# A change to a kernel

A Trainium2 kernel in raw Bass for eight cores. Each change is traced through the code before it is run; then its result is given, and at the end why.

## The inputs

The reference program's inputs, by name, type and shape, before any split over the cores:

~~~text
L0_attn_hidden_states: float32 [8, 512, 128]
L0_attn_Wq: float32 [128, 128]
L0_attn_bq: float32 [128]
L0_attn_Wk: float32 [128, 128]
L0_attn_bk: float32 [128]
L0_attn_Wv: float32 [128, 128]
L0_attn_bv: float32 [128]
L0_attn_Wo: float32 [128, 128]
L0_attn_bo: float32 [128]
L0_attn_dist_emb: float32 [73, 8]
L0_ffn_Win: float32 [128, 64]
L0_ffn_bin_: float32 [64]
L0_ffn_W1: float32 [64, 16]
L0_ffn_b1: float32 [64, 16]
L0_ffn_W2: float32 [64, 16]
L0_ffn_b2: float32 [64]
L0_ffn_Wout: float32 [64, 128]
L0_ffn_bout: float32 [128]
~~~

## The kernel

This version passes the check below.

~~~python
from contextlib import ExitStack
import numpy as np
import concourse.bass as bass
from concourse import mybir
from concourse.bass_utils import run_bass_kernel_spmd
F32 = mybir.dt.float32
F16 = mybir.dt.float16
ALU = mybir.AluOpType
ACT = mybir.ActivationFunctionType
AX_X = mybir.AxisListType.X
NCORES = 8
L, H = 512, 128
NH, D = 16, 8
LEFT, RIGHT = 64, 8
NPOS = LEFT + RIGHT + 1
M, INNER = 64, 16
P = 128
LT = L // P
LN_EPS = 1e-5
SCALE = float(D) ** -0.5
VW = 16
GQ = 16
NPAIR = L // GQ
HG = NH // 2
CH = 64
NCH = L // CH
GC = CH // GQ
BQ = 32
NEXP = NCH * LT
J = 4
NBLK = L // J
CB = CH // J
PARTS = 4
MROW = 3 * 2 * D
RBEG = GQ + RIGHT
RTILE = P
KR, KL = 0, L - RBEG
KW = KL + L
KT0 = RTILE - RBEG
TW = KW - KT0
TL = L - RTILE
YOFF = P + LEFT - J
YL = YOFF + P
YROFF = -J
YR = P + J
YLEN = YL + YR
E_WQ, E_WK, E_ID, E_COL = 0, H, 2 * H, 3 * H
COL_BQ, COL_BK, COL_EL, COL_ER, COL_BIN, COL_B2, COL_BV = range(7)
NCOL = 7
E_M4 = E_COL + NCOL
E_M8 = E_M4 + J
E_TL, E_TR, E_LO, E_NLO = (E_M8 + HG + n for n in range(4))
E_END = E_M8 + HG + 4
L_WV, L_WO, L_WIN, L_WOUT = 0, H, 2 * H, 2 * H + M
L_ROW = L_WOUT + 2 * H
L_W1 = L_ROW + 2 * H
L_B1, L_W2 = L_W1 + INNER, L_W1 + 2 * INNER
L_END = L_W1 + 3 * INNER
Q_BANK, K_BANK = 0, 1
B0 = 3
O_BANK = 7
AHEAD = 7
VSTEP = AHEAD + LT + 1
SUMS, TURN, OUT = range(3)
def events():
    ev = []
    for lt in range(LT):
        done = VSTEP + 2 * LT * lt + LT
        ev += [(done + 1, SUMS, lt), (done + 2, TURN, lt), (done + 3, OUT, lt)]
    return ev
EVENTS = events()
NSTEP = EVENTS[-1][0] + 1
def row_chunk(k):
    if k == NPAIR - 1:
        return NCH - 1
    return k // GC - 1 if k % GC == 0 and GC <= k < NPAIR else None
def ring_banks(k):
    return [0, 1, 2] + ([O_BANK] if k <= VSTEP - 2 else []) + ([B0 + 2, B0 + 3] if k <= AHEAD - 2 else [])
def ring_plan():
    order = [2, 0, O_BANK, 1, B0 + 2, B0 + 3]
    user, plan = {}, {}
    for k in range(NPAIR):
        for who in [("max", 2 * k), ("max", 2 * k + 1)] + ([("row", row_chunk(k))] if row_chunk(k) is not None else []):
            bank = next(b for b in order if b in ring_banks(k))
            plan[who] = bank, user.get(bank)
            user[bank] = who
            order.remove(bank)
            order.append(bank)
    return plan, user
PLAN, _ = ring_plan()
def last_user(banks, before):
    return max(n for (what, n), (bank, _) in PLAN.items() if what == "max" and bank in banks and n < 2 * before)
def in_band(rt, first, n):
    lt = first // P
    if rt == lt:
        return True
    if rt < lt:
        return rt * P + P - 1 > first - LEFT
    return rt * P < first + n - 1 + RIGHT
def build(nc, x, early, late, toep_raw, out):
    q_d = [nc.dram_tensor(f"q_heads_{n}", [2, 4, 2, D, L], F16, kind="Internal").ap() for n in ("hi", "lo")]
    k_d = [nc.dram_tensor(f"keys_{n}", [2, 4, 2 * D, TW], F16, kind="Internal").ap() for n in ("hi", "lo")]
    with ExitStack() as ctx:
        def sb(name, shape, dt=F32):
            return ctx.enter_context(nc.sbuf_tensor(name, shape, dt))
        def pb(name, shape):
            return ctx.enter_context(nc.psum_tensor(name, shape, F32))
        def sem(name):
            return ctx.enter_context(nc.semaphore(name))
        base = sb("base", [P, LT, H])
        ew = sb("ew", [P, E_END])
        lw = sb("lw", [P, L_END])
        traw = sb("traw", [P, YLEN])
        toep = sb("toep", [P, YLEN], F16)
        tlow = sb("tlow", [P, YLEN], F16)
        colc = sb("colc", [P, 5])
        stats = sb("stats", [P, LT, 6])
        mv = sb("mv", [P, LT, 2])
        var = sb("var", [P, LT])
        std = sb("std", [P, LT])
        tmp = sb("tmp", [P, 3, LT])
        rstd = sb("rstd", [P, LT])
        warm = sb("warm", [P, 2])
        xn = sb("xn", [P, LT, H])
        xT = sb("xT", [P, L])
        qnh = sb("qnh", [P, L], F16)
        qnl = sb("qnl", [P, L], F16)
        kh = sb("kh", [P, KW], F16)
        kl = sb("kl", [P, TW], F16)
        bqc = sb("bqc", [P, NH, NBLK], F16)
        bq3 = sb("bq3", [P, NBLK, NH, J], F16)
        m4h = sb("m4h", [P, J], F16)
        qjh = sb("qjh", [P, J, NBLK], F16)
        qjl = sb("qjl", [P, J, NBLK], F16)
        ident16 = sb("ident16", [P, P], F16)
        sel = sb("sel", [P, 2, NH, PARTS, D], F16)
        bd = sb("bd", [P, NPAIR, GQ // J, HG, J], F16)
        kst = sb("kst", [P, 4, TW], F16)
        qbd = sb("qbd", [P, 4, 2, L], F16)
        vrow = sb("vrow", [P, LT, NH, VW])
        prob = sb("prob", [P, 2, LT, P // BQ, NH, BQ])
        osb = sb("osb", [P, L])
        rden = sb("rden", [P, NH])
        onorm = sb("onorm", [P, NH, D])
        oT = sb("oT", [P, P])
        mcol = sb("mcol", [P, NCH, 2, 2, GC // 2], F16)
        mrow = sb("mrow", [GC, 2, 2 * P], F16)
        rows = sb("rows", [P, H])
        s_in = sb("s_in", [P, L // 2])
        relu = sb("relu", [P, INNER, L // 2])
        gT = sb("gT", [P, L // 2])
        ps = pb("ps", [P, 8, L])
        ps_b, ps_o = ps[:, B0:B0 + 4], ps[:, O_BANK]
        ident = ew[:, E_ID:E_ID + P]
        def col(n):
            return ew[:, E_COL + n:E_COL + n + 1]
        d_x, d_early, d_late, d_toep = sem("d_x"), sem("d_early"), sem("d_late"), sem("d_toep")
        d_kst, d_qbd = sem("d_kst"), sem("d_qbd")
        d_q, d_k = ([sem(f"{n}_{x}") for x in ("hi", "lo")] for n in ("d_q", "d_k"))
        c_stats, c_var, c_rstd, c_col, c_xn = sem("c_stats"), sem("c_var"), sem("c_rstd"), sem("c_col"), sem("c_xn")
        t_full, c_xTa, c_xTd = sem("t_full"), sem("c_xTa"), sem("c_xTd")
        q_full, k_full, v_full, s_full, b_sel = sem("q_full"), sem("k_full"), sem("v_full"), sem("s_full"), sem("b_sel")
        c_qn, c_qnl, c_qjl, c_kh, c_kl, c_toep, c_toepl = (sem(n) for n in ("c_qn", "c_qnl", "c_qjl", "c_kh", "c_kl", "c_toep", "c_toepl"))
        c_sel, c_bqc, h_turn, c_id = sem("c_sel"), sem("c_bqc"), sem("h_turn"), sem("c_id")
        c_v, c_s, c_base, c_rows, c_m4 = sem("c_v"), sem("c_s"), sem("c_base"), sem("c_rows"), sem("c_m4")
        c_qj, c_bd, c_qbd0, c_kst0, c_po = sem("c_qj"), sem("c_bd"), sem("c_qbd0"), sem("c_kst0"), sem("c_po")
        c_bq0, c_bqp = sem("c_bq0"), sem("c_bqp")
        a_full, a_free, b_full, e_done = sem("a_full"), sem("a_free"), sem("b_full"), sem("e_done")
        p_done, o_free, s_rec = sem("p_done"), sem("o_free"), sem("s_rec")
        w_full, w_free, o_full, o_ev = sem("w_full"), sem("w_free"), sem("o_full"), sem("o_ev")
        r_full, g_step, d_out = sem("r_full"), sem("g_step"), sem("d_out")
        d_m = [sem("d_m0"), sem("d_m1")]
        NQDMA = 12
        NG = 10
        NBD = 5
        def load_diagonal(eng, a, x):
            for g in range(2):
                for r in range(2):
                    row = 64 * g + 2 * D * a + D * r
                    eng.dma_start(qbd[row:row + D, :, r], q_d[x][g, :, r].rearrange("s d q -> d s q")).then_inc(d_qbd, 16)
        def load_keys(eng, a, x):
            for g in range(2):
                row = 64 * g + 2 * D * a
                eng.dma_start(kst[row:row + 2 * D], k_d[x][g].rearrange("s r k -> r s k")).then_inc(d_kst, 16)
        def spread_head(op, h):
            return op(bd[:, :, :, h].rearrange("p u b j -> p (u b) j"), qnh[:].rearrange("p (b j) -> p b j", j=J), ew[:, E_M8 + h:E_M8 + h + 1], None, ALU.mult)
        with nc.Block() as block:
            @block.sync
            def _(sp):
                sp.dma_start(base[:], x.rearrange("(t p) f -> p t f", p=P)).then_inc(d_x, 16)
                sp.dma_start(traw[:], toep_raw).then_inc(d_toep, 16)
                sp.dma_start(lw[:], late).then_inc(d_late, 16)
                sp.wait_ge(c_qn, 1)
                sp.dma_start(q_d[0].rearrange("g s r d q -> (g s r d) q"), qnh[:]).then_inc(d_q[0], 16)
                sp.wait_ge(c_qnl, 1)
                sp.dma_start(q_d[1].rearrange("g s r d q -> (g s r d) q"), qnl[:]).then_inc(d_q[1], 16)
                sp.wait_ge(d_q[0], 16)
                sp.wait_ge(c_qbd0, 1)
                load_diagonal(sp, 0, 0)
                load_diagonal(sp, 1, 0)
                sp.wait_ge(d_q[1], 16)
                load_diagonal(sp, 2, 1)
                for c in range(NCH):
                    sp.wait_ge(w_free, c + 1)
                    for u in range(2):
                        dst = bass.AP(qbd, MROW * 8 * L + CH * c + 2 * GQ * u, [[64 * 8 * L, 2], [L, HG], [1, 2 * GQ]])
                        src = bass.AP(mrow, (u * 2 + c % 2) * 2 * P, [[2 * 4 * P, 2], [2 * GQ, HG], [1, 2 * GQ]])
                        sp.dma_start(dst, src).then_inc(d_m[c % 2], 16)
                for n in range(LT):
                    sp.wait_ge(o_ev, 3 * n + 3)
                    sp.dma_start(out[n * P:(n + 1) * P], base[:, n]).then_inc(d_out, 16)
                sp.wait_ge(d_out, 16 * LT)
            @block.gpsimd
            def _(pool):
                ones = float(np.array([0x3C003C00], np.uint32).view(np.float32)[0])
                nc.gpsimd.memset(kst[:].rearrange("p s k -> p (s k)").bitcast(F32), ones).then_inc(c_kst0, 1)
                nc.gpsimd.memset(sel[:].rearrange("p x h a d -> p (x h a d)").bitcast(F32), 0.0).then_inc(c_sel, 1)
                nc.gpsimd.memset(qbd[:].rearrange("p s r q -> p (s r q)").bitcast(F32), 0.0).then_inc(c_qbd0, 1)
                pool.wait_ge(d_early, 16)
                nc.gpsimd.tensor_copy(m4h[:], ew[:, E_M4:E_M4 + J]).then_inc(c_m4, 1)
                nc.gpsimd.tensor_copy(ident16[:], ident).then_inc(c_id, 1)
                pool.wait_ge(c_sel, 1)
                for x, a in ((0, 0), (0, 1), (1, 2)):
                    nc.gpsimd.tensor_copy(sel[:, x, :, a], ident.rearrange("p (h d) -> p h d", d=D)).then_inc(c_sel, 1)
                pool.wait_ge(d_late, 16)
                nc.gpsimd.tensor_tensor(rows[:], lw[:, L_ROW:L_ROW + H], lw[:, L_ROW + H:L_ROW + 2 * H], ALU.add).then_inc(c_rows, 1)
                pool.wait_ge(c_m4, 1)
                pool.wait_ge(c_bqc, 4)
                for n in range(1, NCH):
                    for first in (CB * n, CB * n + 8):
                        b = slice(first, first + 8)
                        shape = [P, 8, NH, J]
                        nc.gpsimd.tensor_tensor(bq3[:, b], bqc[:, :, b].rearrange("p h b -> p b h").unsqueeze(3).broadcast_to(shape),
                                                m4h[:].unsqueeze(1).unsqueeze(1).broadcast_to(shape), ALU.mult).then_inc(c_bqp, 1)
                w2 = lw[:, L_W2:L_W2 + INNER].unsqueeze(2).broadcast_to([P, INNER, L // 2])
                n = 0
                for first in (0, INNER // 2):
                    pool.wait_ge(r_full, first + INNER // 2)
                    half = relu[:, first:first + INNER // 2]
                    nc.gpsimd.tensor_tensor(half, half, w2[:, first:first + INNER // 2], ALU.mult).then_inc(g_step, 1)
                    n += 1
                    for m in (4, 2, 1):
                        pool.wait_ge(g_step, n)
                        nc.gpsimd.tensor_tensor(half[:, 0:m], half[:, 0:m], half[:, m:2 * m], ALU.add).then_inc(g_step, 1)
                        n += 1
                    if first == 0:
                        pool.wait_ge(g_step, n)
                        nc.gpsimd.tensor_scalar(relu[:, 0], relu[:, 0], 1.0, col(COL_B2), ALU.mult, ALU.add).then_inc(g_step, 1)
                        n += 1
                pool.wait_ge(g_step, n)
                nc.gpsimd.tensor_tensor(gT[:], relu[:, 0], relu[:, INNER // 2], ALU.add).then_inc(g_step, 1)
                pool.wait_ge(c_xn, LT)
                pool.wait_ge(c_rows, 1)
                nc.gpsimd.tensor_tensor(base[:], base[:], rows[:].unsqueeze(1).broadcast_to([P, LT, H]), ALU.add).then_inc(c_base, 1)
            @block.tensor
            def _(pe):
                def wait_bank(before):
                    if before:
                        what, n = before
                        pe.wait_ge(a_free if what == "max" else w_free, n + 1)
                def max_pair(p):
                    order = []
                    for n, s in enumerate((1, 0)):
                        bank, before = PLAN["max", 2 * p + n]
                        order.append((s, bank))
                        wait_bank(before)
                    if p % GC == 0 and p > 0:
                        pe.wait_ge(c_bqp, 2 * (p // GC))
                    c1 = min(L, GQ * p + RBEG)
                    for k0, k1, off in ((0, c1, KL), (c1, L, KR - RBEG)):
                        if k1 > k0:
                            for s, bank in order[::-1]:
                                rows64 = slice(64 * s, 64 * s + 64)
                                w = bd[rows64, p].rearrange("p b h j -> p (b h j)")
                                nc.tensor.matmul(ps[:, bank, k0:k1], w, kh[rows64, off + k0:off + k1], start=(k0 == 0), stop=True,
                                                 skip_group_check=True, tile_position=(64 * s, 0))
                    for s, bank in order:
                        for b in range(GQ // J):
                            q0 = GQ * p + J * b
                            k0 = max(0, q0 - LEFT)
                            y = k0 - q0 + YOFF
                            m = nc.tensor.matmul(ps[32 * b:32 * b + 32, bank, k0:c1], bq3[:, q0 // J, HG * s:HG * s + HG].rearrange("p h j -> p (h j)"),
                                                 toep[:, y:y + c1 - k0], start=False, stop=True, skip_group_check=True,
                                                 tile_position=(0, 32 * b))
                        m.then_inc(a_full, 1)
                n_turn = [0]
                def exp_unit(i):
                    c, rt = i // LT, i % LT
                    lt = c * CH // P
                    k0 = RTILE * (rt - 1) if rt > lt else TL + P * rt
                    y0 = YL + P * rt + YROFF if rt > lt else P * rt + YOFF
                    if i >= 2:
                        pe.wait_ge(e_done, i - 1)
                    if i == 1:
                        pe.wait_ge(a_free, last_user((B0 + 2, B0 + 3), NPAIR) + 1)
                    if rt == 0:
                        pe.wait_ge(d_m[c % 2], 16 * 2 * (c // 2 + 1))
                    q0, bank = CH * c, 2 * (i % 2)
                    blocks = [q for q in range(q0, q0 + CH, J) if in_band(rt, q, J)]
                    if not blocks:
                        for s in range(4):
                            for g in range(2):
                                rows64 = slice(64 * g, 64 * g + 64)
                                m = nc.tensor.matmul(ps_b[:, bank + g, 2 * CH * s:2 * CH * (s + 1)].rearrange("p (r q) -> p r q", r=2),
                                                     kst[rows64, s, k0:k0 + P], qbd[rows64, s, :, q0:q0 + CH],
                                                     start=(s == 0), stop=True, skip_group_check=True, tile_position=(64 * g, 0))
                    else:
                        banks = [ps_b[:, bank + n].rearrange("p (h q) -> p h q", q=BQ) for n in range(2)]
                        n_turn[0] += 1
                        for turn in range(2):
                            if turn:
                                pe.wait_ge(h_turn, n_turn[0])
                            for s in range(4):
                                for g in range(2):
                                    n = (g + turn) % 2
                                    rows64, h = slice(64 * g, 64 * g + 64), 8 * g + 2 * s
                                    m = nc.tensor.matmul(banks[n][:, h:h + 2], kst[rows64, s, k0:k0 + P], qbd[rows64, s, :, q0 + BQ * n:q0 + BQ * (n + 1)],
                                                         start=(turn == 0 and s == 0), stop=True, skip_group_check=True, tile_position=(64 * g, 0))
                            if not turn:
                                m.then_inc(h_turn, 1)
                            for q in blocks[turn * len(blocks) // 2:(turn + 1) * len(blocks) // 2]:
                                n, at = (q - q0) // BQ, q % BQ
                                m = nc.tensor.matmul(banks[n][:, :, at:at + J], toep[:, y0 - q:y0 - q + P], bq3[:, q // J],
                                                     start=False, stop=True, skip_group_check=True)
                    m.then_inc(b_full, 1)
                def values(lt, rt):
                    if rt == 0:
                        if lt:
                            pe.wait_ge(o_ev, 3 * lt)
                        else:
                            pe.wait_ge(a_free, last_user((O_BANK,), NPAIR) + 1)
                    pe.wait_ge(e_done, LT * (2 * lt + 1) + rt + 1)
                    for h in range(NH):
                        m = nc.tensor.matmul(ps_o[32 * (h % 4):32 * (h % 4) + VW, h // 4 * P:(h // 4 + 1) * P], vrow[:, rt, h],
                                             prob[:, lt % 2, rt, :, h], start=(rt == 0 and h < 4), stop=(rt == LT - 1),
                                             skip_group_check=True, tile_position=(0, 32 * (h % 4)))
                    m.then_inc(p_done, 1)
                def row(c):
                    bank, before = PLAN["row", c]
                    wait_bank(before)
                    pe.wait_ge(a_free, 2 * GC * (c + 1))
                    for n in range(2):
                        m = nc.tensor.matmul(ps[0:GC, bank, n * P:(n + 1) * P], mcol[:, c, n].rearrange("p s u -> p (s u)"), ident16[:],
                                             start=(n == 0), stop=True, skip_group_check=True)
                    m.then_inc(w_full, 1)
                def event(what, i):
                    if what == SUMS:
                        pe.wait_ge(o_free, i + 1)
                        for qd in range(4):
                            m = nc.tensor.transpose(ps_o[:, qd * P:(qd + 1) * P], osb[:, qd * P:(qd + 1) * P], ident)
                    if what == TURN:
                        pe.wait_ge(o_ev, 3 * i + 1)
                        m = nc.tensor.transpose(ps_o[:, 0:P], onorm[:].rearrange("p h d -> p (h d)"), ident)
                    if what == OUT:
                        pe.wait_ge(o_ev, 3 * i + 2)
                        pe.wait_ge(g_step, NG)
                        nc.tensor.matmul(ps_o[:, 0:P], oT[:], lw[:, L_WO:L_WO + H], start=True, stop=False)
                        o = L_WOUT + i // 2 * H
                        m = nc.tensor.matmul(ps_o[:, 0:P], gT[:, i % 2 * P:(i % 2 + 1) * P], lw[:, o:o + H], start=False, stop=True)
                    m.then_inc(o_full, 1)
                pe.wait_ge(d_early, 16)
                for n in range(LT):
                    pe.wait_ge(c_xn, n + 1)
                    nc.tensor.transpose(ps_b[:, n, 0:P], xn[:, n], ident).then_inc(t_full, 1)
                pe.wait_ge(c_xTa, 2)
                pe.wait_ge(c_xTd, 2)
                nc.tensor.matmul(ps[:, Q_BANK], ew[:, E_WQ:E_WQ + H], xT[:], start=True, stop=True).then_inc(q_full, 1)
                nc.tensor.matmul(ps[:, K_BANK], ew[:, E_WK:E_WK + H], xT[:], start=True, stop=True).then_inc(k_full, 1)
                pe.wait_ge(c_sel, 4)
                for x in range(2):
                    if x:
                        pe.wait_ge(c_qjl, 1)
                    else:
                        pe.wait_ge(c_qj, 1)
                    for h in range(NH):
                        for j in range(J):
                            o = h % 4 * NBLK
                            m = nc.tensor.matmul(ps_b[32 * j:32 * j + 32, h // 4, o:o + NBLK],
                                                 sel[:, x, h].rearrange("p a d -> p (a d)"), (qjl if x else qjh)[:, j],
                                                 start=(x == 0 and h % 4 == 0), stop=True, skip_group_check=True, tile_position=(0, 32 * j))
                m.then_inc(b_sel, 1)
                pe.wait_ge(d_late, 16)
                pe.wait_ge(c_po, 2)
                for h in range(2):
                    m = nc.tensor.matmul(ps_o[M * h:M * h + M, 0:L // 2], lw[:, L_WIN:L_WIN + M], xT[:, h * (L // 2):(h + 1) * (L // 2)],
                                         start=True, stop=True)
                m.then_inc(s_full, 1)
                pe.wait_ge(c_bd, 2)
                pe.wait_ge(c_kh, 2)
                pe.wait_ge(c_qjl, 1)
                pe.wait_ge(c_qnl, 1)
                pe.wait_ge(c_toepl, 2)
                pe.wait_ge(c_bq0, 1)
                pe.wait_ge(c_id, 1)
                for k in range(NSTEP):
                    if k == 1:
                        pe.wait_ge(c_bq0, 2)
                        pe.wait_ge(c_s, 1)
                        pe.wait_ge(c_kl, 2)
                    if k == 2:
                        pe.wait_ge(c_bqc, 4)
                    if k < NPAIR:
                        max_pair(k)
                        if row_chunk(k) is not None:
                            row(row_chunk(k))
                    if k == 2:
                        for n in range(LT):
                            m = nc.tensor.matmul(ps_b[:, 0, n * P:(n + 1) * P], xT[:, n * P:(n + 1) * P], lw[:, L_WV:L_WV + H],
                                                 start=(n == 0), stop=True, skip_group_check=True)
                        m.then_inc(v_full, 1)
                    i = k - AHEAD
                    if i == 0:
                        pe.wait_ge(d_kst, 16 * 6)
                        pe.wait_ge(d_qbd, 16 * NQDMA)
                        pe.wait_ge(c_v, 1)
                        pe.wait_ge(c_po, 1)
                    if 0 <= i < NEXP:
                        exp_unit(i)
                    i -= LT + 1
                    if 0 <= i < NEXP and i % (2 * LT) < LT:
                        values(i // (2 * LT), i % (2 * LT))
                    for step, what, i in EVENTS:
                        if step == k:
                            event(what, i)
            @block.vector
            def _(dve):
                def row(c):
                    dve.wait_ge(w_full, c + 1)
                    if c >= 2:
                        dve.wait_ge(d_m[c % 2], 16 * 2 * (c // 2))
                    src = ps[0:GC, PLAN["row", c][0], 0:2 * P]
                    nc.vector.tensor_copy(mrow[:, c % 2].rearrange("m (h x j) -> m x h j", h=HG, j=J),
                                          src.rearrange("m (x h j) -> m x h j", h=HG, j=J)).then_inc(w_free, 1)
                def event(what, i):
                    dve.wait_ge(o_full, 3 * i + 1 + what)
                    if what == SUMS:
                        sums = ps_o.rearrange("p (h i) -> p h i", h=NH)
                        nc.vector.reciprocal(rden[:], sums[:, :, D]).then_inc(s_rec, 1)
                        dve.wait_ge(s_rec, i + 1)
                        nc.vector.tensor_tensor(onorm[:], sums[:, :, 0:D], rden[:].unsqueeze(2).broadcast_to([P, NH, D]), ALU.mult).then_inc(o_ev, 1)
                    if what == TURN:
                        nc.vector.tensor_scalar(oT[:], ps_o[:, 0:P], col(COL_BV), None, ALU.add).then_inc(o_ev, 1)
                    if what == OUT:
                        dve.wait_ge(c_base, 1)
                        nc.vector.tensor_tensor(base[:, i], base[:, i], ps_o[:, 0:P], ALU.add).then_inc(o_ev, 1)
                nc.vector.memset(vrow[:, :, :, D:VW], 1.0).then_inc(c_po, 1)
                nc.vector.memset(ps_o, 0.0).then_inc(c_po, 1)
                dve.wait_ge(d_early, 16)
                for n, e in enumerate((E_TL, E_TR)):
                    nc.vector.tensor_scalar(colc[:, n:n + 1], ew[:, e:e + 1], ew[:, E_NLO:E_NLO + 1], None, ALU.mult).then_inc(c_col, 1)
                nc.vector.scalar_tensor_tensor(out=colc[:, 2:3], in0=col(COL_ER), scalar=col(COL_EL), in1=col(COL_BK),
                                               op0=ALU.subtract, op1=ALU.add).then_inc(c_col, 1)
                dve.wait_ge(d_x, 16)
                for n in range(LT):
                    m = nc.vector.bn_stats(stats[:, n], base[:, n])
                m.then_inc(c_stats, 1)
                dve.wait_ge(c_stats, 1)
                for n in range(LT):
                    m = nc.vector.bn_aggr(mv[:, n], stats[:, n])
                m.then_inc(c_stats, 1)
                dve.wait_ge(c_stats, 2)
                nc.vector.tensor_scalar(var[:], mv[:, :, 1], LN_EPS, None, ALU.add).then_inc(c_var, 1)
                dve.wait_ge(c_var, 2)
                nc.vector.reciprocal(tmp[:, 0], std[:]).then_inc(c_rstd, 1)
                dve.wait_ge(c_rstd, 1)
                nc.vector.scalar_tensor_tensor(out=tmp[:, 1], in0=tmp[:, 0], scalar=-0.5, in1=tmp[:, 0], op0=ALU.mult, op1=ALU.mult).then_inc(c_rstd, 1)
                dve.wait_ge(c_rstd, 2)
                nc.vector.tensor_tensor(tmp[:, 2], tmp[:, 1], var[:], ALU.mult).then_inc(c_rstd, 1)
                dve.wait_ge(c_rstd, 3)
                nc.vector.scalar_tensor_tensor(out=rstd[:], in0=tmp[:, 2], scalar=1.5, in1=tmp[:, 0], op0=ALU.add, op1=ALU.mult).then_inc(c_rstd, 1)
                dve.wait_ge(c_rstd, 4)
                for n in range(LT):
                    nc.vector.tensor_scalar(xn[:, n], base[:, n], mv[:, n, 0:1], rstd[:, n:n + 1], ALU.subtract, ALU.mult).then_inc(c_xn, 1)
                for n in (1, 3):
                    dve.wait_ge(t_full, n + 1)
                    nc.vector.tensor_copy(xT[:, n * P:(n + 1) * P], ps_b[:, n, 0:P]).then_inc(c_xTd, 1)
                dve.wait_ge(c_toep, 2)
                for y0, y1, e in ((0, YL, E_TL), (YL, YLEN, E_TR)):
                    nc.vector.scalar_tensor_tensor(out=toep[:, y0:y1], in0=traw[:, y0:y1], scalar=ew[:, e:e + 1],
                                                   in1=tlow[:, y0:y1], op0=ALU.subtract, op1=ALU.subtract).then_inc(c_toepl, 1)
                dve.wait_ge(c_qn, 1)
                for h in range(NBD):
                    m = spread_head(nc.vector.tensor_scalar, h)
                m.then_inc(c_bd, 1)
                dve.wait_ge(c_qj, 1)
                nc.vector.scalar_tensor_tensor(out=qjl[:], in0=ps[:, Q_BANK].rearrange("p (b j) -> p j b", j=J), scalar=col(COL_BQ), in1=qjh[:],
                                               op0=ALU.add, op1=ALU.subtract).then_inc(c_qjl, 1)
                nc.vector.scalar_tensor_tensor(out=qnl[:], in0=ps[:, Q_BANK], scalar=col(COL_BQ), in1=qnh[:], op0=ALU.add, op1=ALU.subtract).then_inc(c_qnl, 1)
                dve.wait_ge(c_kh, 2)
                nc.vector.scalar_tensor_tensor(out=kl[:, 0:TL], in0=ps[:, K_BANK, RTILE:L], scalar=colc[:, 2:3], in1=kh[:, KT0:KL],
                                               op0=ALU.add, op1=ALU.subtract).then_inc(c_kl, 1)
                dve.wait_ge(b_sel, 1)
                dve.wait_ge(c_m4, 1)
                for u in range(GC):
                    shape = [P, GQ // J, NH, J]
                    b = slice(u * GQ // J, (u + 1) * GQ // J)
                    m = nc.vector.tensor_tensor(bq3[:, b], ps_b.rearrange("p n (h b) -> p b (n h)", h=4)[:, b].unsqueeze(3).broadcast_to(shape),
                                                m4h[:].unsqueeze(1).unsqueeze(1).broadcast_to(shape), ALU.mult)
                    if u == 0:
                        m.then_inc(c_bq0, 1)
                        nc.vector.scalar_tensor_tensor(out=kl[:, TL:TW], in0=ps[:, K_BANK], scalar=col(COL_BK), in1=kh[:, KL:KW],
                                                       op0=ALU.add, op1=ALU.subtract).then_inc(c_kl, 1)
                m.then_inc(c_bq0, 1)
                for k in range(NSTEP):
                    if k < NPAIR:
                        for n, s in enumerate((1, 0)):
                            dve.wait_ge(a_full, 2 * k + n + 1)
                            u = k % GC
                            nc.vector.tensor_reduce(mcol[:, k // GC, u % 2, s, u // 2:u // 2 + 1], ps[:, PLAN["max", 2 * k + n][0]], AX_X, ALU.max,
                                                    negate=True).then_inc(a_free, 1)
                            if row_chunk(k) is not None and n == (k == NPAIR - 1):
                                row(row_chunk(k))
                    for step, what, i in EVENTS:
                        if step == k:
                            event(what, i)
            @block.scalar
            def _(act):
                act.dma_start(ew[:], early).then_inc(d_early, 16)
                act.wait_ge(d_early, 16)
                nc.scalar.activation(warm[:, 0:1], ew[:, E_ID:E_ID + 1], ACT.Sqrt)
                act.wait_ge(c_var, 1)
                nc.scalar.activation(std[:], var[:], ACT.Sqrt).then_inc(c_var, 1)
                nc.scalar.activation(warm[:, 1:2], ew[:, E_ID:E_ID + 1], ACT.Exp)
                act.wait_ge(d_toep, 16)
                act.wait_ge(c_col, 2)
                lo = ew[:, E_LO:E_LO + 1]
                nc.scalar.activation(tlow[:, 0:YL], traw[:, 0:YL], ACT.Identity, bias=colc[:, 0:1], scale=lo).then_inc(c_toep, 1)
                nc.scalar.activation(tlow[:, YL:YLEN], traw[:, YL:YLEN], ACT.Identity, bias=colc[:, 1:2], scale=lo).then_inc(c_toep, 1)
                for n in (0, 2):
                    act.wait_ge(t_full, n + 1)
                    nc.scalar.copy(xT[:, n * P:(n + 1) * P], ps_b[:, n, 0:P]).then_inc(c_xTa, 1)
                act.wait_ge(q_full, 1)
                nc.scalar.activation(qnh[:], ps[:, Q_BANK], ACT.Identity, bias=col(COL_BQ), scale=1.0).then_inc(c_qn, 1)
                nc.scalar.activation(qjh[:], ps[:, Q_BANK].rearrange("p (b j) -> p j b", j=J), ACT.Identity, bias=col(COL_BQ), scale=1.0).then_inc(c_qj, 1)
                act.wait_ge(k_full, 1)
                act.wait_ge(c_col, 3)
                nc.scalar.activation(kh[:, KL:KW], ps[:, K_BANK], ACT.Identity, bias=col(COL_BK), scale=1.0).then_inc(c_kh, 1)
                nc.scalar.activation(kh[:, KR:KL], ps[:, K_BANK, RBEG:L], ACT.Identity, bias=colc[:, 2:3], scale=1.0).then_inc(c_kh, 1)
                act.wait_ge(c_kh, 2)
                act.dma_start(k_d[0].rearrange("g s r k -> (g s r) k"), kh[:, KT0:KW]).then_inc(d_k[0], 16)
                act.wait_ge(c_qn, 1)
                for h in range(NBD, HG):
                    m = nc.scalar.activation(bd[:, :, :, h].rearrange("p u b j -> p (u b) j"), qnh[:].rearrange("p (b j) -> p b j", j=J),
                                             ACT.Copy, scale=ew[:, E_M8 + h:E_M8 + h + 1])
                m.then_inc(c_bd, 1)
                act.wait_ge(s_full, 1)
                nc.scalar.activation(s_in[:], ps_o[:, 0:L // 2], ACT.Identity, bias=col(COL_BIN), scale=1.0).then_inc(c_s, 1)
                act.wait_ge(c_kl, 2)
                act.dma_start(k_d[1].rearrange("g s r k -> (g s r) k"), kl[:]).then_inc(d_k[1], 16)
                act.wait_ge(c_bq0, 2)
                for n in range(4):
                    nc.scalar.copy(bqc[:, 4 * n:4 * n + 4].rearrange("p h b -> p (h b)"), ps_b[:, n]).then_inc(c_bqc, 1)
                act.wait_ge(d_k[0], 16)
                act.wait_ge(c_kst0, 1)
                load_keys(act, 0, 0)
                load_keys(act, 2, 0)
                act.wait_ge(v_full, 1)
                nc.scalar.copy(vrow[:, :, :, 0:D], ps_b[:, 0].rearrange("p (n h d) -> p n h d", n=LT, h=NH)).then_inc(c_v, 1)
                act.wait_ge(d_k[1], 16)
                load_keys(act, 1, 1)
                def mlp_relu(k):
                    nc.scalar.activation(relu[:, k], s_in[:], ACT.Relu, bias=lw[:, L_B1 + k:L_B1 + k + 1],
                                         scale=lw[:, L_W1 + k:L_W1 + k + 1]).then_inc(r_full, 1)
                act.wait_ge(c_s, 1)
                act.wait_ge(d_late, 16)
                for k in range(INNER // 2):
                    mlp_relu(k)
                def take_sums(lt):
                    act.wait_ge(p_done, LT * (lt + 1))
                    if lt:
                        act.wait_ge(o_full, 3 * lt - 2)
                    nc.scalar.copy(osb[:], ps_o).then_inc(o_free, 1)
                for i in range(NEXP):
                    c, rt = i // LT, i % LT
                    lt = c * CH // P
                    act.wait_ge(b_full, i + 1)
                    if lt >= 2:
                        act.wait_ge(p_done, LT * (lt - 2) + rt + 1)
                    q = c % 2 * 2
                    dst = prob[:, lt % 2, rt, q:q + 2]
                    src = ps_b[:, 2 * (i % 2):2 * (i % 2) + 2].rearrange("p n m -> p (n m)")
                    if any(in_band(rt, first, J) for first in range(c * CH, c * CH + CH, J)):
                        dst, src = dst.rearrange("p n h q -> p (n h q)"), src
                    else:
                        dst, src = dst.rearrange("p n h q -> p h n q"), src.rearrange("p (h n q) -> p h n q", n=2, q=BQ)
                    nc.scalar.activation(dst, src, ACT.Exp, scale=SCALE).then_inc(e_done, 1)
                    if i < INNER // 2:
                        mlp_relu(INNER // 2 + i)
                    if i % (2 * LT) == 1 and i > 1:
                        take_sums(i // (2 * LT) - 1)
                take_sums(LT - 1)
def lay_out(a):
    def f(name):
        return np.asarray(a[name])
    emb = f("L0_attn_dist_emb")
    p = np.arange(P)
    part = p // D % PARTS
    low = (part == 1).astype(np.float32)
    early = np.concatenate([
        f("L0_attn_Wq").T, f("L0_attn_Wk").T, np.eye(P, dtype=np.float32),
        f("L0_attn_bq")[:, None], f("L0_attn_bk")[:, None], emb[0][p % D][:, None], emb[NPOS - 1][p % D][:, None],
        f("L0_ffn_bin_")[p % M][:, None], f("L0_ffn_b2")[p % M][:, None],
        f("L0_attn_bv")[:, None], (p[:, None] // 32 == np.arange(J)).astype(np.float32),
        (p[:, None] // D % HG == np.arange(HG)).astype(np.float32),
        np.where(part < 3, emb[0][p % D], 0)[:, None], np.where(part < 3, emb[NPOS - 1][p % D], 0)[:, None],
        low[:, None], -low[:, None]], axis=1)
    wout = np.zeros((P, 2, H), np.float32)
    for h in range(2):
        wout[M * h:M * h + M, h] = f("L0_ffn_Wout")
    rows = [np.broadcast_to(f(n)[None], (P, H)) for n in ("L0_attn_bo", "L0_ffn_bout")]
    inner = [np.concatenate([f(n)] * 2, axis=0) for n in ("L0_ffn_W1", "L0_ffn_b1", "L0_ffn_W2")]
    late = np.concatenate([f("L0_attn_Wv").T, f("L0_attn_Wo").T, f("L0_ffn_Win"), wout.reshape(P, 2 * H), *rows, *inner], axis=1)
    y = np.concatenate([np.arange(YL) - YOFF, np.arange(YR) - YROFF])
    at = np.clip(y[None] - (p // 32)[:, None], -LEFT, RIGHT) + LEFT
    raw = np.where(part[:, None] < 3, emb[at, (p % D)[:, None]], 0).astype(np.float32)
    return {n: np.ascontiguousarray(v) for n, v in (("early", early), ("late", late), ("toep_raw", raw))}
def build_program():
    nc = bass.Bass("TRN2", target_bir_lowering=False)
    shapes = (("x", [L, H]), ("early", [P, E_END]), ("late", [P, L_END]), ("toep_raw", [P, YLEN]))
    ins = [nc.dram_tensor(n, s, F32, kind="ExternalInput").ap() for n, s in shapes]
    build(nc, *ins, nc.dram_tensor("out", [L, H], F32, kind="ExternalOutput").ap())
    return nc
def kernel(**inputs):
    hidden = np.asarray(inputs["L0_attn_hidden_states"])
    weights = lay_out(inputs)
    per_core = [{"x": np.ascontiguousarray(hidden[c]), **weights} for c in range(NCORES)]
    r = run_bass_kernel_spmd(build_program(), per_core, core_ids=list(range(NCORES)))
    return np.stack([r.results[c]["out"] for c in range(NCORES)])
~~~

## The check

Each version is built for the chip and then run in the instruction-level simulator with its race detector on. The run must end, and the outputs must be finite and agree with the reference within bounds. A version can fail by a data race, a semaphore race, a deadlock, NaN or inf, wrong values, a read of memory that it has not written, or a refusal by the build. The simulator fills memory that was never written with NaN and refuses most reads of bytes that still belong to an earlier tile.

## Change 1, to the kernel above

~~~diff
--- before.py
+++ after.py
@@ -166,7 +166,7 @@
         c_qj, c_bd, c_qbd0, c_kst0, c_po = sem("c_qj"), sem("c_bd"), sem("c_qbd0"), sem("c_kst0"), sem("c_po")
         c_bq0, c_bqp = sem("c_bq0"), sem("c_bqp")
         a_full, a_free, b_full, e_done = sem("a_full"), sem("a_free"), sem("b_full"), sem("e_done")
-        p_done, o_free, s_rec = sem("p_done"), sem("o_free"), sem("s_rec")
+        p_done, o_free, o_half, s_rec = sem("p_done"), sem("o_free"), sem("o_half"), sem("s_rec")
         w_full, w_free, o_full, o_ev = sem("w_full"), sem("w_free"), sem("o_full"), sem("o_ev")
         r_full, g_step, d_out = sem("r_full"), sem("g_step"), sem("d_out")
         d_m = [sem("d_m0"), sem("d_m1")]
@@ -207,7 +207,7 @@
                         src = bass.AP(mrow, (u * 2 + c % 2) * 2 * P, [[2 * 4 * P, 2], [2 * GQ, HG], [1, 2 * GQ]])
                         sp.dma_start(dst, src).then_inc(d_m[c % 2], 16)
                 for n in range(LT):
-                    sp.wait_ge(o_ev, 3 * n + 3)
+                    sp.wait_ge(o_ev, 3 * max(n, 1) + 3)
                     sp.dma_start(out[n * P:(n + 1) * P], base[:, n]).then_inc(d_out, 16)
                 sp.wait_ge(d_out, 16 * LT)
             @block.gpsimd
@@ -232,6 +232,9 @@
                         shape = [P, 8, NH, J]
                         nc.gpsimd.tensor_tensor(bq3[:, b], bqc[:, :, b].rearrange("p h b -> p b h").unsqueeze(3).broadcast_to(shape),
                                                 m4h[:].unsqueeze(1).unsqueeze(1).broadcast_to(shape), ALU.mult).then_inc(c_bqp, 1)
+                pool.wait_ge(c_xn, LT)
+                pool.wait_ge(c_rows, 1)
+                nc.gpsimd.tensor_tensor(base[:], base[:], rows[:].unsqueeze(1).broadcast_to([P, LT, H]), ALU.add).then_inc(c_base, 1)
                 w2 = lw[:, L_W2:L_W2 + INNER].unsqueeze(2).broadcast_to([P, INNER, L // 2])
                 n = 0
                 for first in (0, INNER // 2):
@@ -249,9 +252,6 @@
                         n += 1
                 pool.wait_ge(g_step, n)
                 nc.gpsimd.tensor_tensor(gT[:], relu[:, 0], relu[:, INNER // 2], ALU.add).then_inc(g_step, 1)
-                pool.wait_ge(c_xn, LT)
-                pool.wait_ge(c_rows, 1)
-                nc.gpsimd.tensor_tensor(base[:], base[:], rows[:].unsqueeze(1).broadcast_to([P, LT, H]), ALU.add).then_inc(c_base, 1)
             @block.tensor
             def _(pe):
                 def wait_bank(before):
@@ -347,16 +347,23 @@
                     if what == SUMS:
                         pe.wait_ge(o_free, i + 1)
                         for qd in range(4):
+                            if i == LT - 1 and qd == 2:
+                                pe.wait_ge(o_half, 1)
                             m = nc.tensor.transpose(ps_o[:, qd * P:(qd + 1) * P], osb[:, qd * P:(qd + 1) * P], ident)
                     if what == TURN:
                         pe.wait_ge(o_ev, 3 * i + 1)
                         m = nc.tensor.transpose(ps_o[:, 0:P], onorm[:].rearrange("p h d -> p (h d)"), ident)
                     if what == OUT:
+                        if i:
+                            pe.wait_ge(g_step, NG)
+                            pe.wait_ge(o_ev, 3 * i + 2)
+                            for n in ((0, 1) if i == 1 else (i,)):
+                                o = L_WOUT + n // 2 * H
+                                nc.tensor.matmul(ps_o[:, n % 2 * P:(n % 2 + 1) * P], gT[:, n % 2 * P:(n % 2 + 1) * P], lw[:, o:o + H],
+                                                 start=(n != 1), stop=(n == 0), skip_group_check=True)
                         pe.wait_ge(o_ev, 3 * i + 2)
-                        pe.wait_ge(g_step, NG)
-                        nc.tensor.matmul(ps_o[:, 0:P], oT[:], lw[:, L_WO:L_WO + H], start=True, stop=False)
-                        o = L_WOUT + i // 2 * H
-                        m = nc.tensor.matmul(ps_o[:, 0:P], gT[:, i % 2 * P:(i % 2 + 1) * P], lw[:, o:o + H], start=False, stop=True)
+                        m = nc.tensor.matmul(ps_o[:, i % 2 * P:(i % 2 + 1) * P], oT[:], lw[:, L_WO:L_WO + H], start=(i == 0), stop=True,
+                                             skip_group_check=True)
                     m.then_inc(o_full, 1)
                 pe.wait_ge(d_early, 16)
                 for n in range(LT):
@@ -401,7 +408,7 @@
                         pe.wait_ge(c_bqc, 4)
                     if k < NPAIR:
                         max_pair(k)
-                        if row_chunk(k) is not None:
+                        if row_chunk(k) is not None and k < NPAIR - 1:
                             row(row_chunk(k))
                     if k == 2:
                         for n in range(LT):
@@ -419,6 +426,8 @@
                     i -= LT + 1
                     if 0 <= i < NEXP and i % (2 * LT) < LT:
                         values(i // (2 * LT), i % (2 * LT))
+                    if k == NPAIR - 1:
+                        row(NCH - 1)
                     for step, what, i in EVENTS:
                         if step == k:
                             event(what, i)
@@ -432,6 +441,10 @@
                     nc.vector.tensor_copy(mrow[:, c % 2].rearrange("m (h x j) -> m x h j", h=HG, j=J),
                                           src.rearrange("m (x h j) -> m x h j", h=HG, j=J)).then_inc(w_free, 1)
                 def event(what, i):
+                    if what == SUMS and i == LT - 1:
+                        dve.wait_ge(p_done, LT * LT)
+                        dve.wait_ge(o_full, 3 * i)
+                        nc.vector.tensor_copy(osb[:, L // 2:L], ps_o[:, L // 2:L]).then_inc(o_half, 1)
                     dve.wait_ge(o_full, 3 * i + 1 + what)
                     if what == SUMS:
                         sums = ps_o.rearrange("p (h i) -> p h i", h=NH)
@@ -441,8 +454,11 @@
                     if what == TURN:
                         nc.vector.tensor_scalar(oT[:], ps_o[:, 0:P], col(COL_BV), None, ALU.add).then_inc(o_ev, 1)
                     if what == OUT:
-                        dve.wait_ge(c_base, 1)
-                        nc.vector.tensor_tensor(base[:, i], base[:, i], ps_o[:, 0:P], ALU.add).then_inc(o_ev, 1)
+                        if i == 0:
+                            dve.wait_ge(c_base, 1)
+                        n = 0 if i == 1 else i
+                        tiles, sums = base[:, n:i + 1], ps_o[:, n % 2 * P:(i % 2 + 1) * P].rearrange("p (t f) -> p t f", f=P)
+                        nc.vector.tensor_tensor(tiles, tiles, sums, ALU.add).then_inc(o_ev, 1)
                 nc.vector.memset(vrow[:, :, :, D:VW], 1.0).then_inc(c_po, 1)
                 nc.vector.memset(ps_o, 0.0).then_inc(c_po, 1)
                 dve.wait_ge(d_early, 16)
@@ -569,7 +585,8 @@
                     act.wait_ge(p_done, LT * (lt + 1))
                     if lt:
                         act.wait_ge(o_full, 3 * lt - 2)
-                    nc.scalar.copy(osb[:], ps_o).then_inc(o_free, 1)
+                    half = L if lt < LT - 1 else L // 2
+                    nc.scalar.copy(osb[:, 0:half], ps_o[:, 0:half]).then_inc(o_free, 1)
                 for i in range(NEXP):
                     c, rt = i // LT, i % LT
                     lt = c * CH // P
~~~

### Trace

**Step 1. The hunks, in order.**
- Semaphores: `o_half` is added beside `o_free`.
- SP output loop: `sp.wait_ge(o_ev, 3 * max(n, 1) + 3)` alters the wait for tile 0 of `base`.
- Pool: the `base` plus `rows` add (`c_base`) moves ahead of the MLP tail, with its two waits.
- PE `SUMS`: for `i == LT - 1`, `qd == 2`, a wait on `o_half`.
- PE `OUT`: tile 0 gets only the `oT` product; trip 1 does the `gT` products of tiles 0 and 1. Column blocks `i % 2` of `ps_o` (bank 7) are used, with new start flags.
- PE step loop: `row(NCH - 1)` moves behind `exp_unit` and `values` at k = 31.
- DVE `SUMS`, i = 3: copies `ps_o[:, 256:512]` into `osb`, increments `o_half`.
- DVE `OUT`: `c_base` is waited for once; trip 1 adds two tiles.
- ACT `take_sums(3)`: copies only columns 0:256.

**Step 2. The Pool move.** Does `base` change while someone still reads it? `pool.wait_ge(c_xn, LT)` needs all four `xn` instructions, the last DVE readers of raw `base`. `c_rows` covers `rows`. The next Pool waits concern `r_full`, which ACT raises without needing `c_base`. `g_step` still counts 1+3+1+1+3+1 = 10 = `NG`. Closed.

**Step 3. OUT for i = 0.** PE waits `o_ev >= 2` and runs `oT` into columns 0:128 with `start=(i == 0)`, so True. DVE waits `o_full >= 3`, then `c_base`; n = 0, tiles `base[:, 0:1]`, sums `ps_o[:, 0:128]`. Tile 0 lacks its MLP part at this point. `o_ev` becomes 3.

**Step 4. OUT for i = 1.** PE waits `g_step >= 10` and `o_ev >= 5`. For n = 0: columns 0:128, start True, which clears the bank's bits on all four quadrants. For n = 1: columns 128:256, start False; those bits are clear, so it overwrites, as the Trainium skill's PSUM page states for a matmul without `first_mm`. Then `oT` into columns 128:256 with start False: the bits are set, so it adds. DVE takes n = 0, `base[:, 0:2]` and `ps_o[:, 0:256]` shaped [128, 2, 128]. Tile 0 receives its MLP part, tile 1 both. The values are right.

The same-engine read of `base[:, 0]` after OUT 0 wrote it needs an order. It has one: `values(1, 0)` waits `o_ev >= 3`, then come `p_done`, `o_free` and `o_full` 4, and DVE waits for each later `o_full`. Closed by that chain.

**Step 5. OUT for i = 2 and 3.** For i = 2, n = 2: columns 0:128, weights `L_WOUT + H`, start True; `oT` then adds at 0:128; DVE adds `base[:, 2:3]`. For i = 3: columns 128:256, start True, `oT` adds there; DVE reads `ps_o[:, 128:256]`. Earlier readers of those columns are covered by `o_ev >= 3i + 2`. SP waits 6, 6, 9, 12, so tile 0 leaves only after its second add. Closed.

**Step 6. The moved row.** Can PE block at k = 31 before `row(7)`? `exp_unit(24)` has c = 6, rt = 0: it waits `d_m[0] >= 128`, which needs rows 0, 2, 4, 6; row 6 was issued at k = 28. `values(2, 3)` waits `e_done >= 24`, which is exp unit 23, fed earlier. DVE reaches row 7 after both reduces of k = 31, whose matmuls come before. Chunk 7's first exp unit is i = 28 at k = 35, after `row(7)`. The row's ring bank is among 0, 1, 2 since k is past `VSTEP - 2`, so banks 3 to 6 are untouched. No cycle.

**Step 7. Deadlock in the split copy.** DVE waits `p_done >= 16` and `o_full >= 9`; values(3, 3) gives the first at k = 39, OUT 2 the second at k = 35. DVE does not wait on PE's `SUMS` 3 before its copy, and PE's `o_half` wait needs only that copy. No cycle. The old contents of `osb[:, 256:512]` were read by the transposes of SUMS 2, which finished by `o_full` 7. Right half written by DVE, left by ACT, with PE reading blocks 2 and 3 after `o_half`: SBUF is ordered.

**Step 8. The same split seen from bank 7.** Which two engines can be in that bank together? ACT: `act.wait_ge(p_done, LT * (lt + 1))`, so 16, and `o_full >= 7`, then it reads `ps_o[:, 0:half]`. DVE: `dve.wait_ge(p_done, LT * LT)`, also 16, and `o_full >= 9`, then it reads `ps_o[:, L // 2:L]`. `ps_o` is `ps[:, O_BANK]`, one 2 KiB bank, all 128 partitions. The two copies are released by the same `p_done` 16, and neither waits on the other. ACT waits for neither `o_half` nor any later DVE count; DVE waits for no `o_free`.

The Trainium skill's PSUM page says any two different engines on one bank and quadrant at the same time raise `PSUM_COLLISION`, ScalarE read against VectorE read included, at disjoint columns too. ACT also has the exp units before it, but unit 31 precedes values(3, 3), so both engines may stand waiting for the same increment.

**Step 9. A second pair.** PE in SUMS 3 waits `o_free >= 4`, which only ACT's left copy gives, then transposes blocks 0 and 1 into `ps_o[:, 0:256]`. The wait on `o_half` comes only at `qd == 2`. DVE's read of columns 256:512 may still run: a PE write against a DVE read in bank 7, unordered by any line. The columns are disjoint, but the bank is the same.

**Step 10. Does the rest of the kernel overlap engines in a bank?** On the shared banks checked, no. DVE waits `c_qj` before reading the Q bank, `c_kh` 2 before the K bank, and ACT waits `c_bq0` 2 before reading `ps_b` for `bqc`. PE waits `c_s` before pair 1 takes bank 7. The split copy stands alone in lacking such an edge.

**Step 11. Weighing.** Arithmetic, start flags, counts and operand rules hold, and no deadlock appears. What remains is the unordered pair of ACT and DVE reads in bank 7, likely to overlap because one increment releases both, followed by PE's writes against DVE's read. The forecast is a PSUM bank conflict, reported as a data race; a pass is possible only if the detector goes by address rather than bank.

Verdict before the run: it fails with a data race (chance of passing: 17 in 100).

### Result

The version failed with a data race.

~~~text
PsumBankConflict: PSUM bank conflict (core 0): DVE READ(ps) and the earlier Activation READ(ps) both use PSUM bank 7, partitions 0-31, and nothing orders them: the earlier instruction is Activation instruction #81 and engine DVE is only synchronized with Activation instructions through #80.
Prior Instruction I-2129 : ACT TensorCopy out=[dt.float32@osb_set:[[512, 128], [1, 256]]] in=[dt.float32@ps_set+3584:[[4096, 128], [1, 256]]]  update:S[o_free]++1
Current Instruction I-1963 : DVE TensorCopy out=[dt.float32@osb_set+256:[[512, 128], [1, 256]]] in=[dt.float32@ps_set+3840:[[4096, 128], [1, 256]]]  update:S[o_half]++1
~~~

## Trying a fix

Step 8 found it: Activation #81 (I-2129, `+3584`) and DVE I-1963 (`+3840`) read bank 7, DVE being synchronized only through #80. Step 9's PE write against DVE is the same slip. Both need edges: DVE after `o_free` 4, PE's first transpose after `o_half`.

~~~diff
--- before.py
+++ after.py
@@ -348,5 +348,5 @@
                         pe.wait_ge(o_free, i + 1)
                         for qd in range(4):
-                            if i == LT - 1 and qd == 2:
+                            if i == LT - 1 and qd == 0:
                                 pe.wait_ge(o_half, 1)
                             m = nc.tensor.transpose(ps_o[:, qd * P:(qd + 1) * P], osb[:, qd * P:(qd + 1) * P], ident)
@@ -444,4 +444,5 @@
                     if what == SUMS and i == LT - 1:
                         dve.wait_ge(p_done, LT * LT)
+                        dve.wait_ge(o_free, LT)
                         dve.wait_ge(o_full, 3 * i)
                         nc.vector.tensor_copy(osb[:, L // 2:L], ps_o[:, L // 2:L]).then_inc(o_half, 1)
~~~

`o_free` reaches 4 only after ACT's left copy, so DVE's read follows it, and all four transposes then follow `o_half`. ACT's last copy needs `p_done` 16 and `o_full` 7, neither of which waits on this DVE copy, so no cycle forms. The halves still go through two engines. The remaining risk is a fault hidden behind this one in the shared OUT columns or the moved row, where the recount finds orders and counts intact. Chance of passing: 91 in 100.

The patched version passed the check.

The run confirms that the two edges together pass, with no cycle; the patched version was not run on a chip, and neither hunk was tested alone. The patch cures the fault: ACT's read, DVE's read and PE's writes now follow one another in bank 7. It gives up the overlap of the two copies and of PE's first transposes with the right copy. Transposing into a bank of `ps_b`, idle after ACT has read unit 31, could avoid the second loss.

## Why change 1 failed

The rule, from the Trainium skill's PSUM page: two different engines may not access one bank and quadrant at once, two reads included. Before the change ACT alone copied `ps_o`; PE waited for `o_free` before it wrote there, and DVE for `o_full` before it read.

A chip would be harmed whenever the accesses overlap: colliding reads mostly return wrong data.

The trace in hindsight. The forecast was right. Step 8 decided it, and it holds.

The result settles the doubt in step 11: the detector goes by bank, since the reported ranges start at +3584 and +3840 and are 256 wide each. Step 9's second pair, PE's transposes of blocks 0 and 1 against DVE's read, was not reported, and no run tested it alone.

To carry over. When a copy out of PSUM is split between two engines, check that each half lies in its own bank (or quadrant) or that a semaphore orders the two; disjoint columns do not help, even for two reads.
